# A change to a kernel

A Trainium2 kernel in raw Bass. Each change is traced through the code before it is run; then its result is given, and at the end why.

## The inputs

The reference program's inputs, by name, type and shape:

~~~text
x: float32 [64, 128, 128]
ctx_768: float32 [64, 77, 96]
L0_xattn_w_q: float32 [128, 1024]
L0_xattn_w_kv: float32 [96, 2048]
L0_xattn_w_out: float32 [1024, 128]
L0_xattn_b_out: float32 [128]
L0_ffn_router_w: float32 [8, 128]
L0_ffn_w1: float32 [8, 176, 128]
L0_ffn_w2: float32 [8, 128, 176]
L0_ffn_w3: float32 [8, 176, 128]
L0_ffn_sw1: float32 [176, 128]
L0_ffn_sw2: float32 [128, 176]
L0_ffn_sw3: float32 [176, 128]
~~~

## The kernel

This version passes the check below.

~~~python
import numpy as np
import concourse.bass as bass
from concourse import mybir
from contextlib import ExitStack
NB, NQ, D = 64, 128, 128
NK, DC = 77, 96
H, DH = 16, 64
E, I, TOPK = 8, 176, 2
GB = 4
NG = NB // GB
HK = H * NK
KR = 96
FU = (E + 1) * I
FC = -(-FU // 128)
FP = FC * 128
SP = [(0, 6), (6, 12), (12, 16)]
CP = [(0, GB), (GB, 34), (34, NB)]
OP = [(0, 6), (6, 11), (11, 16)]
GR = 16
EPS = 1e-5
VBOOST = 128.0
TINY = 2.0 ** -60
BIG = 3.0e38
def program(nc, x_d, ctx_d, wq_d, wk_d, wv_d, wo_d, bo_d, rw_d, w1_d, w3_d, w2_d, sel_d,
            ident_d, rank_d, out_d):
    F, R, HF, BF, U = (mybir.dt.float32, mybir.dt.float32r, mybir.dt.float16, mybir.dt.bfloat16,
                       mybir.dt.uint32)
    ACT, ALU, AX = mybir.ActivationFunctionType, mybir.AluOpType, mybir.AxisListType
    ds = bass.ds
    stack = ExitStack()
    with stack:
        def sb(name, shape, dt=F):
            return stack.enter_context(nc.sbuf_tensor(name, shape, dt))
        def bank(name):
            return stack.enter_context(nc.psum_tensor(name, [128, 512], F))
        def sem(name):
            return stack.enter_context(nc.semaphore(name))
        X = sb("X", [128, NB, D])
        ctx_rows = sb("ctx_raw", [128, NB * NK])
        a_hi = sb("a_hi", [128, H * D], R)
        a_lo = sb("a_lo", [128, H * D], R)
        wv_hi = sb("wv_hi", [DC, H * DH], R)
        wv_lo = sb("wv_lo", [DC, H * DH], R)
        wo = sb("wo", [128, 8, D])
        cg_hi = sb("cg_hi", [DC, GB * NK], R)
        cg_lo = sb("cg_lo", [DC, GB * NK], R)
        cv_hi = sb("cv_hi", [DC, 2, NK], R)
        cv_lo = sb("cv_lo", [DC, 2, NK], R)
        xln = sb("xln", [128, 2, D])
        xT = sb("xT", [128, 2, NQ])
        P = sb("P", [128, 2, HK])
        v_hi = sb("v_hi", [KR, 2, H, DH + 1], HF)
        v_lo = sb("v_lo", [KR, 2, H, DH + 1], HF)
        O = sb("O", [128, 2, H * DH])
        OT = sb("OT", [128, 2, 8, NQ])
        xb = sb("xb", [128, 2, D])
        bo = sb("bo", [128, D])
        top = sb("top", [128, 2, H])
        rec = sb("rec", [128, 2, H])
        bn = sb("bn", [128, 6])
        mv = sb("mv", [128, 2, 2])
        ve = sb("ve", [128, 1])
        rstd = sb("rstd", [128, 2])
        half = sb("half", [128, 4])
        ident = sb("ident", [128, 128])
        w1_hi = sb("w1_hi", [128, FP], R)
        w1_lo = sb("w1_lo", [128, FP], R)
        w3_hi = sb("w3_hi", [128, FP], R)
        w3_lo = sb("w3_lo", [128, FP], R)
        rw = sb("rw", [128, E])
        rw_hi = sb("rw_hi", [128, E], R)
        rw_lo = sb("rw_lo", [128, E], R)
        sel = sb("sel", [128, FP], BF)
        amax = sb("amax", [128, 4])
        amall = sb("amall", [128, 4])
        sc = sb("sc", [128, 8])
        rank = sb("rank", [128, GB, E])
        gT = sb("gT", [128, 2 * GB * NQ], BF)
        NT = GB * NQ
        LAG = 3
        HS, HP = 3, LAG
        with ExitStack() as phase_a:
            def early(name, shape, dt=F):
                return phase_a.enter_context(nc.sbuf_tensor(name, shape, dt))
            G = early("G", [128, 2 * GB, H, NK])
            pt_hi = early("pt_hi", [128, 2, H * NQ], HF)
            pt_lo = early("pt_lo", [128, 2, H * NQ], HF)
        silu = sb("silu", [128, 2, NT])
        gated = sb("gated", [128, 2, NT])
        hid = sb("hid", [128, HS + 1, NT])
        hid_hi = sb("hid_hi", [128, HP + 1, NT], R)
        hid_lo = sb("hid_lo", [128, HP + 1, NT], R)
        w2_hi = sb("w2_hi", [128, FP], R)
        w2_lo = sb("w2_lo", [128, FP], R)
        ctx_raw = ctx_rows[0:DC, :]
        wq_raw = O[0:DH, :, :].rearrange("p a n -> p (a n)")
        wk_raw = OT[0:DH, :, :, :].rearrange("p a c n -> p (a c n)")
        P_flat = P[:, :, :].rearrange("p a n -> p (a n)")
        wv_raw, wo_raw = P_flat[0:DC, 0:H * DH], P_flat[:, H * DH:2 * H * DH]
        w1_raw = pt_hi[:, :, :].rearrange("p a n -> p (a n)").bitcast(F)
        w3_raw = pt_lo[:, :, :].rearrange("p a n -> p (a n)").bitcast(F)
        G_flat = G[:, :, :, :].rearrange("p b h k -> p (b h k)")
        w2_raw = hid[:, :, :].rearrange("p c n -> p (c n)")[:, 0:FP]
        x2T_hi, x2T_lo = a_hi, a_lo
        x2 = ctx_rows[:, 0:NT].rearrange("p (b n) -> p b n", b=GB)
        gate_rows = ctx_rows[:, NT:2 * NT].rearrange("p (b n) -> p b n", b=GB)
        lgT = ctx_rows[0:E, 2 * NT:3 * NT]
        small = ctx_rows[:, 3 * NT:4 * NT]
        y_T = OT[:, 1, :, :].rearrange("p c n -> p (c n)")[:, 0:NT]
        SB = [bank(f"S{p}") for p in range(3)]
        QB = [bank(f"Q{p}") for p in range(2)]
        WB = [bank(f"W{p}") for p in range(3)]
        names = ("ld_x0 ld_x1 ld_x2 ld_ctx0 ld_ctx1 ld_ctx2 ld_qk0 ld_qk1 ld_wv ld_wo ld_w1 ld_w3 ld_rw ld_id ld_sel ld_w2 ld_bo "
                 "ld_rank st_out amax_zero amax_done amax_all scale_step wv_lo_done wo_done a_mm a_hi_done a_lo_done wv_hi_done "
                 "w1_hi_done w3_hi_done w2_hi_done w2_lo_done rw_hi_done w_lo_done half_set ones_set pt_zero "
                 "s_S s_V s_G s_O s_PT s_T s_out s_xT "
                 "a_G a_Vhi a_exp a_PThi a_T a_xT a_cg a_cv "
                 "d_max d_sub d_Vlo d_rec d_On d_PTlo d_res d_bn d_aggr d_xln d_cg d_cv p_ve p_rstd p_xb "
                 "b_x2T b_lgT b_lg b_gT b_a b_b b_g b_y b_yt "
                 "c_x2hi c_lgT c_gT c_silu c_hid c_yT r_hid v_x2lo v_bn v_aggr v_x2 v_gate v_step v_gated v_hid v_out q_rstd q_ve gt_zero").split()
        s = {n: sem(n) for n in names}
        FIRST, LOOP0, LOOP1, LAST = -GB, GB, NB - 2 * GB, NB + 1
        HEAD = NB - GB
        def on(t, lo, hi):
            return not isinstance(t, int) or lo <= t < hi
        def at_slot(t, *which):
            return isinstance(t, int) and t in which
        def wait(eng, name, value):
            if not isinstance(value, int) or value > 0:
                eng.wait_ge(s[name], value)
        def apart(eng):
            eng.nop(nofuse=True)
        def buffer(c, n):
            return c % n if c < FC - 1 else n
        def past(g, c, n):
            return FC * g + (0 if c == FC - 1 else c - n + (c >= n))
        def slots(eng, slot):
            for t in range(FIRST, LOOP0):
                slot(t, t % GB)
            with eng.Fori(1, LOOP1 // GB) as g:
                for j in range(GB):
                    slot(g * GB + j, j)
            for t in range(LOOP1, LAST + 1):
                slot(t, t % GB)
        def q_bank(j, c):
            return (5 * j + (0, 1, 3, 4)[c]) % 2
        def misc(g):
            return WB[0] if isinstance(g, int) and g == 0 else QB[1]
        def x_bank(j):
            return (5 * j + 2) % 2
        block = stack.enter_context(nc.Block())
        @block.sync
        def _(sp):
            for k, (lo, hi) in enumerate(((0, 4), (4, H))):
                sp.dma_start(wk_raw[:, lo * DC:hi * DC], wk_d[:, lo * DC:hi * DC]).then_inc(s[f"ld_qk{k}"], 16)
                sp.dma_start(wq_raw[:, lo * D:hi * D], wq_d[:, lo * D:hi * D]).then_inc(s[f"ld_qk{k}"], 16)
            for k, (lo, hi) in enumerate(CP):
                sp.dma_start(ctx_raw[:, lo * NK:hi * NK], ctx_d[:, lo * NK:hi * NK]).then_inc(s[f"ld_ctx{k}"], 16)
                if k == 0:
                    sp.dma_start(wv_raw, wv_d).then_inc(s["ld_wv"], 16)
            sp.dma_start(w1_raw[:, 0:FP], w1_d).then_inc(s["ld_w1"], 16)
            sp.dma_start(w3_raw[:, 0:FP], w3_d).then_inc(s["ld_w3"], 16)
            sp.dma_start(X[:, 0:GB, :], x_d[:, 0:GB, :]).then_inc(s["ld_x0"], 16)
            sp.dma_start(ident[:, :], ident_d).then_inc(s["ld_id"], 16)
            sp.dma_start(bo[:, :], bo_d).then_inc(s["ld_bo"], 16)
            sp.dma_start(rw[:, :], rw_d).then_inc(s["ld_rw"], 16)
            sp.dma_start(wo_raw, wo_d).then_inc(s["ld_wo"], 16)
            sp.dma_start(X[:, GB:2 * GB, :], x_d[:, GB:2 * GB, :]).then_inc(s["ld_x1"], 16)
            sp.dma_start(X[:, 2 * GB:, :], x_d[:, 2 * GB:, :]).then_inc(s["ld_x2"], 16)
            sp.dma_start(rank[:, :, :], rank_d).then_inc(s["ld_rank"], 16)
            sp.wait_ge(s["s_S"], 3 * HEAD)
            sp.dma_start(w2_raw, w2_d).then_inc(s["ld_w2"], 16)
            with sp.Fori(0, NG) as g:
                sp.wait_ge(s["v_out"], g + 1)
                sp.dma_start(out_d[:, ds(g * GB, GB), :], X[:, ds(g * GB, GB), :]).then_inc(s["st_out"], 16)
            sp.wait_ge(s["st_out"], 16 * NG)
        @block.gpsimd
        def _(pool):
            pool.dma_start(sel[:, :], sel_d).then_inc(s["ld_sel"], 16)
            pool.memset(half[:, :], -0.5).then_inc(s["half_set"], 1)
            pool.memset(amax[:, :], 0.0).then_inc(s["amax_zero"], 1)
            pool.memset(v_lo[:, :, :, :], 0.0).then_inc(s["ones_set"], 1)
            pool.memset(v_hi[:, :, :, :], 1.0).then_inc(s["ones_set"], 1)
            pool.wait_ge(s["amax_done"], 4)
            nc.gpsimd.partition_all_reduce(amall[:, :], amax[:, :], 128, bass.bass_isa.ReduceOp.max).then_inc(s["amax_all"], 1)
            pool.wait_ge(s["ld_bo"], 16)
            pool.wait_ge(s["half_set"], 1)
            def spread(g):
                pool.wait_ge(s["v_aggr"], g + 1)
                apart(pool)
                pool.tensor_scalar(small[:, 12:12 + GB], small[:, 1:2 * GB:2], EPS, 1.0, ALU.add, ALU.mult).then_inc(s["q_ve"], 1)
                pool.wait_ge(s["q_ve"], g + 1)
                pool.tensor_tensor(small[:, 8:8 + GB], small[:, 12:12 + GB], half[:, :], ALU.pow).then_inc(s["q_rstd"], 1)
            def slot(t, j):
                if on(t, -2, NB - 2):
                    wait(pool, "d_aggr", t + 3)
                    apart(pool)
                    pool.tensor_scalar(ve[:, 0:1], mv[:, j % 2, 1:2], EPS, 1.0, ALU.add, ALU.mult).then_inc(s["p_ve"], 1)
                    pool.wait_ge(s["p_ve"], t + 3)
                    pool.tensor_tensor(rstd[:, j % 2:j % 2 + 1], ve[:, 0:1], half[:, 0:1], ALU.pow).then_inc(s["p_rstd"], 1)
                if on(t, 1, NB + 1):
                    if isinstance(t, int):
                        pool.wait_ge(s[("ld_x0", "ld_x1", "ld_x2")[min((t - 1) // GB, 2)]], 16)
                    if at_slot(t, LOOP0 - 1):
                        pool.wait_ge(s["ld_x2"], 16)
                    wait(pool, "d_res", t - 2)
                    k = (j + 1) % 2
                    pool.tensor_tensor(xb[:, k:k + 1, :], X[:, ds(t - 1, 1), :], bo[:, :].rearrange("p (a n) -> p a n", a=1),
                                       ALU.add).then_inc(s["p_xb"], 1)
                if at_slot(t, HEAD):
                    spread(0)
            slots(pool, slot)
            def group(g, more):
                for c in range(FC):
                    pool.wait_ge(s["c_hid"], FC * g + c + 1)
                    k = buffer(c, HP)
                    pool.tensor_tensor(hid_lo[:, k, :], hid[:, buffer(c, HS), :], hid_hi[:, k, :].bitcast(F),
                                       ALU.subtract).then_inc(s["r_hid"], 1)
                    if more and c == 0:
                        spread(g + 1)
            group(0, True)
            with pool.Fori(1, NG - 1) as g:
                group(g, True)
            group(NG - 1, False)
        @block.scalar
        def _(act):
            for q in range(4):
                act.wait_ge(s["a_mm"], q + 1)
                act.activation(a_hi[0:DC, q * 512:(q + 1) * 512], [*SB, QB[0]][q][0:DC, :], ACT.Copy,
                               scale=DH ** -0.5).then_inc(s["a_hi_done"], 1)
            def x2_high(g):
                act.wait_ge(s["b_x2T"], g + 1)
                wait(act, "b_b", FC * (g - 1))
                apart(act)
                act.activation(x2T_hi[:, ds(g % 2 * NT, NT)], misc(g)[:, :], ACT.Copy).then_inc(s["c_x2hi"], 1)
            def logits_out(g):
                act.wait_ge(s["b_lgT"], g + 1)
                act.activation(lgT, misc(g)[0:E, :], ACT.Copy).then_inc(s["c_lgT"], 1)
            def gates_out(g):
                act.wait_ge(s["b_gT"], g + 1)
                apart(act)
                act.activation(gT[:, ds(g % 2 * NT, NT)], misc(g)[:, :], ACT.Copy).then_inc(s["c_gT"], 1)
            def slot(t, j):
                def context_high(t):
                    if isinstance(t, int):
                        act.wait_ge(s["ld_ctx0" if t == FIRST else "ld_ctx1"], 16)
                        if t == 0:
                            act.wait_ge(s["ld_ctx2"], 16)
                    wait(act, "s_G", 4 * (t + 4))
                    apart(act)
                    act.activation(cg_hi[:, :], ctx_raw[:, ds((t + 4) * NK, GB * NK)], ACT.Copy).then_inc(s["a_cg"], 1)
                if at_slot(t, FIRST):
                    context_high(t)
                if on(t, -1, NB - 1):
                    wait(act, "s_V", 2 * t)
                    apart(act)
                    act.activation(cv_hi[:, (j + 1) % 2, :], ctx_raw[:, ds((t + 1) * NK, NK)], ACT.Copy).then_inc(s["a_cv"], 1)
                def v_high(k):
                    wait(act, "s_V", 2 * t + k + 1)
                    if k == 0:
                        wait(act, "s_O", 3 * (t - 1))
                    act.activation(v_hi[0:NK, j % 2, 8 * k:8 * k + 8, 0:DH],
                                   WB[k][0:NK, :].rearrange("p (h n) -> p h n", h=8), ACT.Copy).then_inc(s["a_Vhi"], 1)
                def exps(p):
                    lo, hi = SP[p]
                    wait(act, "d_sub", 3 * t + p + 1)
                    act.activation(P[:, j % 2, lo * NK:hi * NK], P[:, j % 2, lo * NK:hi * NK], ACT.Exp).then_inc(s["a_exp"], 1)
                def g_out(k):
                    wait(act, "s_G", 4 * (t + 4) + k + 1)
                    if k == 0 and j == 0:
                        wait(act, "s_S", 3 * t)
                    half_ = (t // GB + 1) % 2 if isinstance(t, int) else ((t + 4) // GB) % 2
                    apart(act)
                    act.activation(G[:, ds(half_ * GB, GB), 4 * j + k, :],
                                   WB[(2, 0, 1, 0)[k]][:, 0:GB * NK].rearrange("p (b n) -> p b n", b=GB),
                                   ACT.Copy).then_inc(s["a_G"], 1)
                def pt_high(c):
                    wait(act, "s_PT", 4 * t + c + 1)
                    if c == 0:
                        wait(act, "s_O", 3 * (t - 1))
                        if at_slot(t, 0, 1):
                            act.wait_ge(s["pt_zero"], 1)
                    act.activation(pt_hi[0:NK, j % 2, c * 512:(c + 1) * 512], QB[q_bank(j, c)][0:NK, :],
                                   ACT.Copy).then_inc(s["a_PThi"], 1)
                def oT(k):
                    wait(act, "s_T", 2 * (t - 1) + k + 1)
                    wait(act, "s_out", t - 2)
                    act.activation(OT[:, (j + 1) % 2, 4 * k:4 * k + 4, :],
                                   WB[1 + k][:, :].rearrange("p (c n) -> p c n", c=4), ACT.Copy).then_inc(s["a_T"], 1)
                now, gon, old = on(t, 0, NB), on(t, FIRST, NB - GB), on(t, 1, NB + 1)
                if now:
                    v_high(0); v_high(1); exps(0); exps(1)
                if gon:
                    g_out(0)
                if now:
                    exps(2)
                if now:
                    pt_high(0)
                if gon:
                    g_out(1)
                if now:
                    pt_high(1)
                if gon:
                    g_out(2)
                if on(t, -1, NB - 1):
                    wait(act, "s_xT", t + 2)
                    wait(act, "s_S", 3 * t)
                    act.activation(xT[:, (j + 1) % 2, :], QB[x_bank(j)][:, 0:NQ], ACT.Copy).then_inc(s["a_xT"], 1)
                if gon:
                    g_out(3)
                if on(t + 1, FIRST, NB - GB) and j == GB - 1:
                    context_high(t + 1)
                if old:
                    oT(0); oT(1)
                if now:
                    pt_high(2); pt_high(3)
                if at_slot(t, HEAD + 2):
                    x2_high(0)
                if at_slot(t, HEAD + 3):
                    logits_out(0)
                if at_slot(t, HEAD + 4):
                    act.wait_ge(s["ld_w2"], 16)
                    act.wait_ge(s["s_S"], 3 * NB)
                    act.activation(w2_hi[:, :], w2_raw, ACT.Copy).then_inc(s["w2_hi_done"], 1)
                if at_slot(t, FIRST, FIRST + 1):
                    w, hi, raw = (("w1", w1_hi, w1_raw), ("w3", w3_hi, w3_raw))[t - FIRST]
                    act.wait_ge(s["ld_" + w], 16)
                    act.activation(hi[:, :], raw[:, 0:FP], ACT.Copy).then_inc(s[w + "_hi_done"], 1)
                if at_slot(t, FIRST + 2):
                    act.wait_ge(s["ld_rw"], 16)
                    act.activation(rw_hi[:, :], rw[:, :], ACT.Copy).then_inc(s["rw_hi_done"], 1)
                    act.wait_ge(s["scale_step"], 7)
                    act.wait_ge(s["ld_wv"], 16)
                    act.activation(wv_hi[:, :], wv_raw, ACT.Copy, scale=sc[0:DC, 4:5]).then_inc(s["wv_hi_done"], 1)
                    act.wait_ge(s["ld_wo"], 16)
                    act.activation(wo[:, :, :], wo_raw.rearrange("p (c n) -> p c n", c=8), ACT.Copy,
                                   scale=sc[:, 5:6]).then_inc(s["wo_done"], 1)
            slots(act, slot)
            def chunk(g, c):
                act.wait_ge(s["b_a"], FC * g + c + 1)
                wait(act, "v_gated", FC * g + max(c - 1, 0))
                act.activation(silu[:, c % 2, :], SB[c % 2][:, :], ACT.Silu).then_inc(s["c_silu"], 1)
            def hid_high(g, c):
                act.wait_ge(s["v_hid"], FC * g + c + 1)
                wait(act, "b_y", past(g, c, HP))
                act.activation(hid_hi[:, buffer(c, HP), :], hid[:, buffer(c, HS), :], ACT.Copy).then_inc(s["c_hid"], 1)
            def result_out(g):
                act.wait_ge(s["b_y"], FC * (g + 1))
                act.activation(y_T, WB[2][:, :], ACT.Copy).then_inc(s["c_yT"], 1)
            def group(g, more):
                for c in range(FC):
                    if c == LAG and (not isinstance(g, int) or g > 0):
                        result_out(g - 1)
                    chunk(g, c)
                    if more and c == 12:
                        gates_out(g + 1)
                    if c > 0:
                        hid_high(g, c - 1)
                    elif not isinstance(g, int) or g > 0:
                        hid_high(g - 1, FC - 1)
                    if more and c == 5:
                        x2_high(g + 1)
                    if more and c == 6:
                        logits_out(g + 1)
            gates_out(0)
            group(0, True)
            with act.Fori(1, NG - 1) as g:
                group(g, True)
            group(NG - 1, False)
            hid_high(NG - 1, FC - 1)
            result_out(NG - 1)
        @block.vector
        def _(dve):
            for q in range(4):
                dve.wait_ge(s["a_hi_done"], q + 1)
                dve.scalar_tensor_tensor(a_lo[0:DC, q * 512:(q + 1) * 512], [*SB, QB[0]][q][0:DC, :], DH ** -0.5,
                                         a_hi[0:DC, q * 512:(q + 1) * 512].bitcast(F), ALU.mult,
                                         ALU.subtract).then_inc(s["a_lo_done"], 1)
            def scales():
                dve.wait_ge(s["amax_zero"], 1)
                for k, (name, of) in enumerate((("ctx0", 0), ("wv", 3), ("ctx1", 1), ("ctx2", 2))):
                    dve.wait_ge(s["ld_" + name], 16)
                    data = wv_raw if of == 3 else ctx_raw[:, CP[of][0] * NK:CP[of][1] * NK]
                    dve.tensor_reduce(amax[0:DC, of:of + 1], data, AX.X, ALU.max,
                                      apply_absolute_value=True).then_inc(s["amax_done"], 1)
                dve.wait_ge(s["amax_all"], 1)
                dve.tensor_reduce(sc[:, 0:1], amall[:, 0:3], AX.X, ALU.max).then_inc(s["scale_step"], 1)
                dve.tensor_copy(sc[:, 1:2], amall[:, 3:4]).then_inc(s["scale_step"], 1)
                dve.wait_ge(s["scale_step"], 2)
                dve.tensor_scalar(sc[:, 0:2], sc[:, 0:2], TINY, None, ALU.max).then_inc(s["scale_step"], 1)
                dve.wait_ge(s["scale_step"], 3)
                dve.tensor_scalar(sc[:, 2:4].bitcast(U), sc[:, 0:2].bitcast(U), 0x7F800000, None,
                                  ALU.bitwise_and).then_inc(s["scale_step"], 1)
                dve.wait_ge(s["scale_step"], 4)
                dve.tensor_scalar(sc[:, 5:6], sc[:, 2:3], sc[:, 3:4], 1.0 / VBOOST, ALU.mult, ALU.mult).then_inc(s["scale_step"], 1)
                dve.reciprocal(sc[:, 6:8], sc[:, 2:4]).then_inc(s["scale_step"], 1)
                dve.wait_ge(s["scale_step"], 6)
                dve.tensor_scalar(sc[:, 4:5], sc[:, 6:7], sc[:, 7:8], VBOOST, ALU.mult, ALU.mult).then_inc(s["scale_step"], 1)
            steps = []
            def step(ins, g):
                ins.then_inc(s["v_step"], 1)
                steps.append(1)
                dve.wait_ge(s["v_step"], g * STEPS + len(steps))
            STEPS = 16
            def moments(g):
                for i in range(GB):
                    dve.bn_stats(small[:, 16 + 6 * i:22 + 6 * i],
                                 X[:, ds(g * GB + i, 1), :].rearrange("p a n -> p (a n)")).then_inc(s["v_bn"], 1)
                dve.wait_ge(s["v_bn"], GB * (g + 1))
                apart(dve)
                for i in range(GB):
                    last = dve.bn_aggr(small[:, 2 * i:2 * i + 2], small[:, 16 + 6 * i:22 + 6 * i])
                last.then_inc(s["v_aggr"], 1)
            def norm(g):
                wait(dve, "b_x2T", g)
                dve.wait_ge(s["v_aggr"], g + 1)
                dve.wait_ge(s["q_rstd"], g + 1)
                for i in range(GB):
                    last = dve.tensor_scalar(x2[:, i:i + 1, :], X[:, ds(g * GB + i, 1), :], small[:, 2 * i:2 * i + 1],
                                             small[:, 8 + i:9 + i], ALU.subtract, ALU.mult)
                last.then_inc(s["v_x2"], 1)
            def x2_low(g):
                dve.wait_ge(s["c_x2hi"], g + 1)
                dve.tensor_tensor(x2T_lo[:, ds(g % 2 * NT, NT)], misc(g)[:, :], x2T_hi[:, ds(g % 2 * NT, NT)].bitcast(F),
                                  ALU.subtract).then_inc(s["v_x2lo"], 1)
            at = [64 + 32 * i for i in range(8)]
            tile = lambda n: small[:, at[n]:at[n] + GB * E].rearrange("p (b e) -> p b e", e=E)
            lg, eq, pick, pick2, rest, part, down = (tile(n) for n in range(7))
            bf = small[:, at[7]:at[7] + GB * E // 2].bitcast(BF).rearrange("p (b e) -> p b e", e=E)
            best, best_rank = small[:, 48:48 + GB], small[:, 52:52 + GB]
            hi, mid, lo = (gate_rows[:, :, GR * n:GR * n + E] for n in range(3))
            def wide(tiles):
                return tiles.unsqueeze(2).broadcast_to([128, GB, E])
            def largest(of, into, g):
                step(dve.tensor_reduce(best, of, AX.X, ALU.max), g)
                step(dve.tensor_tensor(eq, of, wide(best), ALU.is_equal), g)
                step(dve.tensor_tensor(eq, eq, rank[:, :, :], ALU.mult), g)
                step(dve.tensor_reduce(best_rank, eq, AX.X, ALU.max), g)
                step(dve.tensor_tensor(into, eq, wide(best_rank), ALU.is_equal), g)
            def gates_first(g):
                steps.clear()
                dve.wait_ge(s["b_lg"], g + 1)
                step(dve.tensor_copy(lg, misc(g)[:, 0:GB * E].rearrange("p (b e) -> p b e", e=E)), g)
                largest(lg, pick, g)
            def gates_second(g):
                step(dve.scalar_tensor_tensor(rest, pick, -BIG, lg, ALU.mult, ALU.add), g)
                largest(rest, pick2, g)
            def gates_high(g):
                step(dve.tensor_tensor(pick, pick, pick2, ALU.add), g)
                step(dve.tensor_tensor(pick, pick, lg, ALU.mult), g)
                wait(dve, "b_gT", g)
                if isinstance(g, int) and g == 0:
                    dve.wait_ge(s["gt_zero"], 2)
                step(dve.tensor_copy(bf, pick), g)
                step(dve.tensor_copy(hi, bf), g)
                assert len(steps) == STEPS
            def gates_low(g):
                dve.tensor_tensor(part, pick, hi, ALU.subtract).then_inc(s["v_gate"], 1)
                dve.wait_ge(s["v_gate"], 5 * g + 1)
                dve.tensor_copy(bf, part).then_inc(s["v_gate"], 1)
                dve.wait_ge(s["v_gate"], 5 * g + 2)
                dve.tensor_copy(mid, bf).then_inc(s["v_gate"], 1)
                dve.wait_ge(s["v_gate"], 5 * g + 3)
                dve.tensor_tensor(down, part, mid, ALU.subtract).then_inc(s["v_gate"], 1)
                dve.wait_ge(s["v_gate"], 5 * g + 4)
                dve.tensor_copy(lo, down).then_inc(s["v_gate"], 1)
            def slot(t, j):
                def context_low(t):
                    wait(dve, "a_cg", (t + 8) // GB)
                    dve.tensor_tensor(cg_lo[:, :], ctx_raw[:, ds((t + 4) * NK, GB * NK)], cg_hi[:, :].bitcast(F),
                                      ALU.subtract).then_inc(s["d_cg"], 1)
                if at_slot(t, FIRST):
                    context_low(t)
                def piece_max(p):
                    lo, hi = SP[p]
                    wait(dve, "s_S", 3 * t + p + 1)
                    dve.tensor_reduce(top[:, j % 2, lo:hi], SB[p][:, 0:(hi - lo) * NK].rearrange("p (h k) -> p h k", k=NK),
                                      AX.X, ALU.max).then_inc(s["d_max"], 1)
                def piece_sub(p):
                    lo, hi = SP[p]
                    wait(dve, "d_max", 3 * t + p + 1)
                    if p == 0:
                        wait(dve, "s_PT", 4 * (t - 1))
                        if at_slot(t, 0, 1):
                            dve.wait_ge(s["wv_lo_done"], 1)
                            dve.wait_ge(s["wo_done"], 1)
                    dve.tensor_tensor(P[:, j % 2, lo * NK:hi * NK].rearrange("p (h k) -> p h k", k=NK),
                                      SB[p][:, 0:(hi - lo) * NK].rearrange("p (h k) -> p h k", k=NK),
                                      top[:, j % 2, lo:hi].unsqueeze(2).broadcast_to([128, hi - lo, NK]),
                                      ALU.subtract).then_inc(s["d_sub"], 1)
                def v_low(k):
                    wait(dve, "a_Vhi", 2 * t + k + 1)
                    dve.tensor_tensor(v_lo[0:NK, j % 2, 8 * k:8 * k + 8, 0:DH],
                                      WB[k][0:NK, :].rearrange("p (h n) -> p h n", h=8),
                                      v_hi[0:NK, j % 2, 8 * k:8 * k + 8, 0:DH], ALU.subtract).then_inc(s["d_Vlo"], 1)
                def piece(p):
                    lo, hi = OP[p]
                    return SB[p][:, 0:(hi - lo) * (DH + 1)].rearrange("p (h n) -> p h n", n=DH + 1)
                def sums(p):
                    lo, hi = OP[p]
                    wait(dve, "s_O", 3 * (t - 1) + p + 1)
                    dve.reciprocal(rec[:, (j + 1) % 2, lo:hi].unsqueeze(2), piece(p)[:, :, DH:DH + 1]).then_inc(s["d_rec"], 1)
                def normed(p):
                    lo, hi = OP[p]
                    wait(dve, "d_rec", 3 * (t - 1) + p + 1)
                    wait(dve, "s_T", 2 * (t - 2))
                    dve.tensor_tensor(O[:, (j + 1) % 2, lo * DH:hi * DH].rearrange("p (h n) -> p h n", n=DH),
                                      piece(p)[:, :, 0:DH],
                                      rec[:, (j + 1) % 2, lo:hi].unsqueeze(2).broadcast_to([128, hi - lo, DH]),
                                      ALU.mult).then_inc(s["d_On"], 1)
                def pt_low(c):
                    wait(dve, "a_PThi", 4 * t + c + 1)
                    dve.tensor_tensor(pt_lo[0:NK, j % 2, c * 512:(c + 1) * 512], QB[q_bank(j, c)][0:NK, :],
                                      pt_hi[0:NK, j % 2, c * 512:(c + 1) * 512], ALU.subtract).then_inc(s["d_PTlo"], 1)
                if on(t, 0, NB):
                    piece_max(0); piece_max(1); piece_sub(0); piece_max(2); piece_sub(1); piece_sub(2)
                if on(t, -1, NB - 1):
                    wait(dve, "p_rstd", t + 2)
                    wait(dve, "s_xT", t)
                    k = (j + 1) % 2
                    dve.tensor_scalar(xln[:, k:k + 1, :], X[:, ds(t + 1, 1), :], mv[:, k, 0:1], rstd[:, k:k + 1],
                                      ALU.subtract, ALU.mult).then_inc(s["d_xln"], 1)
                if on(t, 0, NB):
                    v_low(0); v_low(1)
                if on(t, 1, NB + 1):
                    sums(0); sums(1); normed(0); sums(2); normed(1); normed(2)
                if on(t, 0, NB):
                    pt_low(0); pt_low(1)
                if on(t, 2, NB + 2):
                    wait(dve, "s_out", t - 1)
                    wait(dve, "p_xb", t - 1)
                    dve.tensor_tensor(X[:, ds(t - 2, 1), :], WB[2][:, 0:D].rearrange("p (a n) -> p a n", a=1),
                                      xb[:, j % 2:j % 2 + 1, :], ALU.add).then_inc(s["d_res"], 1)
                if on(t, -1, NB - 1):
                    wait(dve, "a_cv", t + 2)
                    dve.tensor_tensor(cv_lo[:, (j + 1) % 2, :], ctx_raw[:, ds((t + 1) * NK, NK)],
                                      cv_hi[:, (j + 1) % 2, :].bitcast(F), ALU.subtract).then_inc(s["d_cv"], 1)
                if on(t, -2, NB - 2):
                    if isinstance(t, int):
                        dve.wait_ge(s[("ld_x0", "ld_x1", "ld_x2")[min((t + 2) // GB, 2)]], 16)
                    if at_slot(t, LOOP0 - 1):
                        dve.wait_ge(s["ld_x2"], 16)
                    dve.bn_stats(bn[:, :], X[:, ds(t + 2, 1), :].rearrange("p a n -> p (a n)")).then_inc(s["d_bn"], 1)
                    dve.wait_ge(s["d_bn"], t + 3)
                    apart(dve)
                    dve.bn_aggr(mv[:, j % 2, :], bn[:, :]).then_inc(s["d_aggr"], 1)
                if on(t + 1, FIRST, NB - GB) and j == GB - 1:
                    context_low(t + 1)
                if at_slot(t, HEAD):
                    dve.memset(gate_rows[:, :, :], 0.0).then_inc(s["gt_zero"], 1)
                    moments(0)
                    dve.wait_ge(s["gt_zero"], 1)
                    dve.memset(gate_rows[:, :, E:E + 1], 1.0).then_inc(s["gt_zero"], 1)
                if at_slot(t, HEAD + 1):
                    norm(0)
                if on(t, 0, NB):
                    pt_low(2); pt_low(3)
                if at_slot(t, HEAD + 2):
                    x2_low(0)
                if at_slot(t, HEAD + 4):
                    dve.wait_ge(s["ld_rank"], 16)
                    gates_first(0)
                    gates_second(0)
                if at_slot(t, FIRST):
                    scales()
                if at_slot(t, FIRST + 2):
                    dve.wait_ge(s["wv_hi_done"], 1)
                    dve.scalar_tensor_tensor(wv_lo[:, :], wv_raw, sc[0:DC, 4:5], wv_hi[:, :].bitcast(F), ALU.mult,
                                             ALU.subtract).then_inc(s["wv_lo_done"], 1)
                if at_slot(t, FIRST + 3):
                    for w, hi, lo, raw in (("w1", w1_hi, w1_lo, w1_raw), ("w3", w3_hi, w3_lo, w3_raw)):
                        dve.wait_ge(s[w + "_hi_done"], 1)
                        dve.tensor_tensor(lo[:, :], raw[:, 0:FP], hi[:, :].bitcast(F), ALU.subtract).then_inc(s["w_lo_done"], 1)
                    dve.wait_ge(s["rw_hi_done"], 1)
                    dve.tensor_tensor(rw_lo[:, :], rw[:, :], rw_hi[:, :].bitcast(F), ALU.subtract).then_inc(s["w_lo_done"], 1)
                    dve.wait_ge(s["w_lo_done"], 3)
                    dve.memset(pt_hi[64:KR, :, :], 0.0)
                    dve.memset(pt_lo[64:KR, :, :], 0.0).then_inc(s["pt_zero"], 1)
            slots(dve, slot)
            def chunk(g, c):
                dve.wait_ge(s["c_silu"], FC * g + c + 1)
                dve.wait_ge(s["b_g"], FC * g + c + 1)
                wait(dve, "v_hid", FC * g + max(c - 1, 0))
                dve.tensor_tensor(gated[:, c % 2, :], WB[c % 2][:, :], silu[:, c % 2, :], ALU.mult).then_inc(s["v_gated"], 1)
                dve.wait_ge(s["v_gated"], FC * g + c + 1)
                dve.wait_ge(s["b_b"], FC * g + c + 1)
                wait(dve, "r_hid", past(g, c, HS))
                dve.tensor_tensor(hid[:, buffer(c, HS), :], (SB[2], QB[0])[c % 2][:, :], gated[:, c % 2, :], ALU.mult).then_inc(s["v_hid"], 1)
            def group(g, more):
                for c in range(FC):
                    chunk(g, c)
                    if more and c == 0:
                        moments(g + 1)
                    if more and c == 2:
                        norm(g + 1)
                    if c == LAG and (not isinstance(g, int) or g > 0):
                        result(g - 1)
                    if more and c == 5:
                        x2_low(g + 1)
                    if more and c == 7:
                        gates_first(g + 1)
                    if more and c == 8:
                        gates_second(g + 1)
                    if more and c == 9:
                        gates_high(g + 1)
                    if more and c == 10:
                        gates_low(g + 1)
            def result(g):
                dve.wait_ge(s["b_yt"], g + 1)
                dve.tensor_tensor(X[:, ds(g * GB, GB), :], QB[1][:, :].rearrange("p (b n) -> p b n", b=GB),
                                  X[:, ds(g * GB, GB), :], ALU.add).then_inc(s["v_out"], 1)
            gates_high(0)
            gates_low(0)
            dve.wait_ge(s["w2_hi_done"], 1)
            dve.wait_ge(s["s_O"], 3 * NB)
            dve.tensor_tensor(w2_lo[:, :], w2_raw, w2_hi[:, :].bitcast(F), ALU.subtract).then_inc(s["w2_lo_done"], 1)
            dve.wait_ge(s["w2_lo_done"], 1)
            group(0, True)
            with dve.Fori(1, NG - 1) as g:
                group(g, True)
            group(NG - 1, False)
            result(NG - 1)
        @block.tensor
        def _(pe):
            for q in range(4):
                pe.wait_ge(s["ld_qk0" if q == 0 else "ld_qk1"], 32)
                for i in range(4):
                    h = 4 * q + i
                    last = pe.matmul([*SB, QB[0]][q][0:DC, i * D:(i + 1) * D], wk_raw[:, h * DC:(h + 1) * DC],
                                     wq_raw[:, h * D:(h + 1) * D], start=True, stop=True)
                last.then_inc(s["a_mm"], 1)
            pe.wait_ge(s["a_lo_done"], 4)
            def three(out, w_hi, w_lo, m_hi, m_lo):
                pe.matmul(out, w_hi, m_hi, start=True, stop=False)
                pe.matmul(out, w_hi, m_lo, start=False, stop=False)
                return pe.matmul(out, w_lo, m_hi, start=False, stop=True)
            def x2_turn(g):
                pe.wait_ge(s["v_x2"], g + 1)
                wait(pe, "v_out", g - 1)
                for i in range(GB):
                    last = pe.transpose(misc(g)[:, i * NQ:(i + 1) * NQ], x2[:, i, :], ident[:, :])
                last.then_inc(s["b_x2T"], 1)
            def logits(g):
                pe.wait_ge(s["v_x2lo"], g + 1)
                at = ds(g % 2 * NT, NT)
                three(misc(g)[0:E, :], rw_hi[:, :], rw_lo[:, :], x2T_hi[:, at], x2T_lo[:, at]).then_inc(s["b_lgT"], 1)
            def logits_turn(g):
                pe.wait_ge(s["c_lgT"], g + 1)
                apart(pe)
                for i in range(GB):
                    last = pe.transpose(misc(g)[:, i * E:(i + 1) * E], lgT[:, i * NQ:(i + 1) * NQ], ident[0:E, 0:E])
                last.then_inc(s["b_lg"], 1)
            def gates_turn(g):
                pe.wait_ge(s["v_gate"], 5 * g + 5)
                for i in range(GB):
                    last = pe.transpose(misc(g)[:, i * NQ:(i + 1) * NQ], gate_rows[:, i, :], ident[:, :])
                last.then_inc(s["b_gT"], 1)
            def slot(t, j):
                def scores():
                    wait(pe, "a_xT", t + 1)
                    wait(pe, "a_G", 4 * (t - j) + 16)
                    half_ = (t // GB) % 2 if isinstance(t, int) else (t // GB) % 2
                    for p, (lo, hi) in enumerate(SP):
                        wait(pe, "d_On", 3 * (t - 2) + p + 1)
                        pe.matmul(SB[p][:, 0:(hi - lo) * NK], xT[:, j % 2, :],
                                  G_flat[:, ds((half_ * GB + j) * HK + lo * NK, (hi - lo) * NK)],
                                  start=True, stop=True).then_inc(s["s_S"], 1)
                def values(k):
                    wait(pe, "d_cv", t + 1)
                    if k == 0 and at_slot(t, HEAD + 3):
                        pe.wait_ge(s["v_x2lo"], 1)
                    if k == 0:
                        wait(pe, "a_G", 4 * (t + 4) if on(t, FIRST, NB - GB) else 4 * (NB - GB))
                    else:
                        wait(pe, "a_T", 2 * (t - 2) + 1)
                    if at_slot(t, 0):
                        pe.wait_ge(s["wv_lo_done"], 1)
                        pe.wait_ge(s["a_G"], 16)
                    cols = slice(k * 512, (k + 1) * 512)
                    three(WB[k][0:NK, :], cv_hi[:, j % 2, :], cv_lo[:, j % 2, :], wv_hi[:, cols],
                          wv_lo[:, cols]).then_inc(s["s_V"], 1)
                def g_piece(k):
                    if k == 0:
                        wait(pe, "d_cg", (t + 8) // GB)
                        wait(pe, "a_T", 2 * (t - 2) + 2)
                        wait(pe, "a_G", 4 * (t + 4))
                    elif k < 3:
                        if on(t, 0, NB):
                            wait(pe, "d_Vlo", 2 * t + k)
                    else:
                        wait(pe, "a_G", 4 * (t + 4) + 2)
                    h = 4 * j + k
                    three(WB[(2, 0, 1, 0)[k]][:, 0:GB * NK], a_hi[0:DC, h * D:(h + 1) * D], a_lo[0:DC, h * D:(h + 1) * D],
                          cg_hi[:, :], cg_lo[:, :]).then_inc(s["s_G"], 1)
                def pv(p):
                    lo, hi = OP[p]
                    b = (j + 1) % 2
                    if on(t, 0, NB):
                        wait(pe, "d_sub", 3 * t + p + 1)
                    else:
                        wait(pe, "d_On", 3 * (t - 2) + p + 1)
                    if p == 0:
                        wait(pe, "d_PTlo", 4 * t)
                        wait(pe, "d_Vlo", 2 * t)
                        if at_slot(t, 1):
                            pe.wait_ge(s["ones_set"], 2)
                    for i, h in enumerate(range(lo, hi)):
                        out = SB[p][:, i * (DH + 1):(i + 1) * (DH + 1)]
                        ph, pl = (w[0:KR, b, h * NQ:(h + 1) * NQ] for w in (pt_hi, pt_lo))
                        pe.matmul(out, ph, v_hi[:, b, h, :], start=True, stop=False)
                        pe.matmul(out, ph, v_lo[:, b, h, :], start=False, stop=False)
                        last = pe.matmul(out, pl, v_hi[:, b, h, :], start=False, stop=True)
                    last.then_inc(s["s_O"], 1)
                def p_turn(c):
                    wait(pe, "a_exp", 3 * t + (1, 2, 2, 3)[c])
                    if c < 3:
                        wait(pe, "d_PTlo", 4 * t + (-1, 0, 2)[c])
                    elif on(t, -1, NB - 1):
                        wait(pe, "a_xT", t + 2)
                    else:
                        wait(pe, "d_PTlo", 4 * t + 1)
                    for i in range(4):
                        h = 4 * c + i
                        last = pe.transpose(QB[q_bank(j, c)][0:NK, i * NQ:(i + 1) * NQ],
                                            P[:, j % 2, h * NK:(h + 1) * NK], ident[:, :])
                    last.then_inc(s["s_PT"], 1)
                def o_turn(k):
                    wait(pe, "d_On", 3 * (t - 1) + k + 2)
                    if k == 0:
                        if on(t, FIRST, NB - GB):
                            wait(pe, "a_G", 4 * (t + 4) + 3)
                        elif on(t, 0, NB):
                            wait(pe, "d_Vlo", 2 * t + 2)
                        else:
                            wait(pe, "a_T", 2 * (t - 2) + 1)
                    else:
                        wait(pe, "d_res", t - 1)
                    for i in range(4):
                        c = 4 * k + i
                        last = pe.transpose(WB[1 + k][:, i * NQ:(i + 1) * NQ], O[:, (j + 1) % 2, c * 128:(c + 1) * 128], ident[:, :])
                    last.then_inc(s["s_T"], 1)
                def project():
                    wait(pe, "a_T", 2 * (t - 1))
                    if on(t, FIRST, NB - GB):
                        wait(pe, "a_G", 4 * (t + 4) + 1)
                    if at_slot(t, 2):
                        pe.wait_ge(s["wo_done"], 1)
                    for c in range(8):
                        last = pe.matmul(WB[2][:, 0:D], OT[:, j % 2, c, :], wo[:, c, :], start=(c == 0), stop=(c == 7))
                    last.then_inc(s["s_out"], 1)
                now, gon, old = on(t, 0, NB), on(t, FIRST, NB - GB), on(t, 1, NB + 1)
                if now:
                    scores(); values(0); values(1)
                if gon:
                    g_piece(0)
                if old:
                    pv(0); pv(1); pv(2)
                if now:
                    p_turn(0)
                if gon:
                    g_piece(1)
                if now:
                    p_turn(1)
                if gon:
                    g_piece(2)
                if on(t, 2, NB + 2):
                    project()
                if on(t, -1, NB - 1):
                    wait(pe, "d_xln", t + 2)
                    if at_slot(t, -1):
                        pe.wait_ge(s["ld_id"], 16)
                    wait(pe, "d_PTlo", 4 * t + 1)
                    pe.transpose(QB[x_bank(j)][:, 0:NQ], xln[:, (j + 1) % 2, :], ident[:, :]).then_inc(s["s_xT"], 1)
                if gon:
                    g_piece(3)
                if old:
                    o_turn(0); o_turn(1)
                if now:
                    p_turn(2); p_turn(3)
                if at_slot(t, HEAD + 2, HEAD + 3):
                    pe.wait_ge(s["d_Vlo"], 2 * t + 1)
                    (x2_turn, logits)[t - HEAD - 2](0)
                if at_slot(t, HEAD + 4):
                    logits_turn(0)
            slots(pe, slot)
            def up(g, c):
                at, cols = ds(g % 2 * NT, NT), slice(c * 128, (c + 1) * 128)
                before = FC * g + max(c - 1, 0)
                wait(pe, "c_silu", before)
                three(SB[c % 2][:, :], w1_hi[:, cols], w1_lo[:, cols], x2T_hi[:, at], x2T_lo[:, at]).then_inc(s["b_a"], 1)
                if c == 0:
                    pe.wait_ge(s["c_gT"], g + 1)
                wait(pe, "v_gated", before)
                pe.matmul(WB[c % 2][:, :], sel[:, cols], gT[:, at], start=True, stop=True).then_inc(s["b_g"], 1)
                wait(pe, "v_hid", before)
                three((SB[2], QB[0])[c % 2][:, :], w3_hi[:, cols], w3_lo[:, cols], x2T_hi[:, at], x2T_lo[:, at]).then_inc(s["b_b"], 1)
            def down(g, c):
                pe.wait_ge(s["r_hid"], FC * g + c + 1)
                if c == 0:
                    wait(pe, "c_yT", g)
                k, cols, first, final = buffer(c, HP), slice(c * 128, (c + 1) * 128), c == 0, c == FC - 1
                pe.matmul(WB[2][:, :], w2_hi[:, cols], hid_hi[:, k, :], start=first, stop=False)
                pe.matmul(WB[2][:, :], w2_hi[:, cols], hid_lo[:, k, :], start=False, stop=False)
                pe.matmul(WB[2][:, :], w2_lo[:, cols], hid_hi[:, k, :], start=False, stop=final).then_inc(s["b_y"], 1)
            def result_turn(g):
                pe.wait_ge(s["c_yT"], g + 1)
                for i in range(GB):
                    last = pe.transpose(QB[1][:, i * NQ:(i + 1) * NQ], y_T[:, i * D:(i + 1) * D], ident[:, :])
                last.then_inc(s["b_yt"], 1)
            def group(g, more):
                for c in range(FC):
                    up(g, c)
                    if more and c == 12:
                        gates_turn(g + 1)
                    if c >= LAG:
                        down(g, c - LAG)
                    elif not isinstance(g, int) or g > 0:
                        down(g - 1, FC - LAG + c)
                    if c == LAG and (not isinstance(g, int) or g > 0):
                        result_turn(g - 1)
                    if more and c == 5:
                        x2_turn(g + 1)
                    if more and c == 6:
                        logits(g + 1)
                    if more and c == 7:
                        logits_turn(g + 1)
            pe.wait_ge(s["w_lo_done"], 3)
            pe.wait_ge(s["ld_sel"], 16)
            pe.wait_ge(s["d_PTlo"], 4 * NB)
            pe.wait_ge(s["a_T"], 2 * NB)
            pe.wait_ge(s["d_On"], 3 * NB)
            pe.wait_ge(s["d_res"], NB)
            gates_turn(0)
            pe.wait_ge(s["w2_lo_done"], 1)
            group(0, True)
            with pe.Fori(1, NG - 1) as g:
                group(g, True)
            group(NG - 1, False)
            for c in range(FC - LAG, FC):
                down(NG - 1, c)
            result_turn(NG - 1)
def kernel(x, ctx_768, L0_xattn_w_q, L0_xattn_w_kv, L0_xattn_w_out, L0_xattn_b_out, L0_ffn_router_w,
           L0_ffn_w1, L0_ffn_w2, L0_ffn_w3, L0_ffn_sw1, L0_ffn_sw2, L0_ffn_sw3):
    import concourse.bacc as bacc
    from concourse.bass_utils import run_bass_kernel_spmd
    f = np.float32
    x, ctx = np.asarray(x), np.asarray(ctx_768)
    wq, wkv, wout, bout = (np.asarray(a) for a in (L0_xattn_w_q, L0_xattn_w_kv, L0_xattn_w_out, L0_xattn_b_out))
    w1, w2, w3 = (np.asarray(a) for a in (L0_ffn_w1, L0_ffn_w2, L0_ffn_w3))
    sw1, sw2, sw3 = (np.asarray(a) for a in (L0_ffn_sw1, L0_ffn_sw2, L0_ffn_sw3))
    inner = H * DH
    pad = np.zeros((FP - FU, D), f)
    sel = np.zeros((128, FP), f)
    for part in range(3):
        for e in range(E + 1):
            if e < E or part == 0:
                sel[part * GR + e, e * I:(e + 1) * I] = 1.0
    rank = np.broadcast_to(np.arange(E, 0, -1, dtype=f), (128, GB, E))
    arrays = {
        "x": x.transpose(1, 0, 2),
        "ctxT": ctx.transpose(2, 0, 1).reshape(DC, NB * NK),
        "wqT": wq.reshape(D, H, DH).transpose(2, 1, 0).reshape(DH, H * D),
        "wkT": wkv[:, :inner].reshape(DC, H, DH).transpose(2, 1, 0).reshape(DH, H * DC),
        "wv": wkv[:, inner:],
        "wo": wout.reshape(8, 128, D).transpose(1, 0, 2).reshape(128, 8 * D),
        "bo": np.broadcast_to(bout, (128, D)),
        "rwT": np.asarray(L0_ffn_router_w).T,
        "w1T": np.concatenate([w1.reshape(E * I, D), sw1, pad]).T,
        "w3T": np.concatenate([w3.reshape(E * I, D), sw3, pad]).T,
        "w2": np.concatenate([w2.transpose(0, 2, 1).reshape(E * I, D), sw2.T, pad]).reshape(FC, 128, D).transpose(1, 0, 2),
        "sel": sel, "ident": np.eye(128, dtype=f), "rank": rank,
    }
    arrays = {n: np.ascontiguousarray(a) for n, a in arrays.items()}
    nc = bacc.Bacc("TRN2", target_bir_lowering=False, num_devices=1)
    ins = [nc.dram_tensor(n + "_in", a.shape, mybir.dt.from_np(a.dtype), kind="ExternalInput").ap() for n, a in arrays.items()]
    out = nc.dram_tensor("y_out", (128, NB, D), mybir.dt.float32, kind="ExternalOutput").ap()
    program(nc, *ins, out)
    got = run_bass_kernel_spmd(nc, [{n + "_in": a for n, a in arrays.items()}], core_ids=[0])
    return got.results[0]["y_out"].transpose(1, 0, 2)
~~~

## The check

Each version is built for the chip and then run in the instruction-level simulator with its race detector on. The run must end, and the outputs must be finite and agree with the reference within bounds. A version can fail by a data race, a semaphore race, a deadlock, NaN or inf, wrong values, a read of memory that it has not written, or a refusal by the build. The simulator fills memory that was never written with NaN and refuses most reads of bytes that still belong to an earlier tile.

## Change 1, to the kernel above

~~~diff
--- before.py
+++ after.py
@@ -183,7 +183,6 @@
             pool.memset(v_hi[:, :, :, :], 1.0).then_inc(s["ones_set"], 1)
             pool.wait_ge(s["amax_done"], 4)
             nc.gpsimd.partition_all_reduce(amall[:, :], amax[:, :], 128, bass.bass_isa.ReduceOp.max).then_inc(s["amax_all"], 1)
-            pool.wait_ge(s["ld_bo"], 16)
             pool.wait_ge(s["half_set"], 1)
             def spread(g):
                 pool.wait_ge(s["v_aggr"], g + 1)
@@ -198,9 +197,17 @@
                     pool.tensor_scalar(ve[:, 0:1], mv[:, j % 2, 1:2], EPS, 1.0, ALU.add, ALU.mult).then_inc(s["p_ve"], 1)
                     pool.wait_ge(s["p_ve"], t + 3)
                     pool.tensor_tensor(rstd[:, j % 2:j % 2 + 1], ve[:, 0:1], half[:, 0:1], ALU.pow).then_inc(s["p_rstd"], 1)
+                if at_slot(t, FIRST + 3):
+                    pool.wait_ge(s["w_lo_done"], 2)
+                    pool.wait_ge(s["p_rstd"], 2)
+                    pool.memset(w1_raw[64:KR, :], 0.0).then_inc(s["pt_zero"], 1)
+                    pool.memset(w3_raw[64:KR, :], 0.0).then_inc(s["pt_zero"], 1)
+                    pool.wait_ge(s["pt_zero"], 2)
                 if on(t, 1, NB + 1):
                     if isinstance(t, int):
                         pool.wait_ge(s[("ld_x0", "ld_x1", "ld_x2")[min((t - 1) // GB, 2)]], 16)
+                    if at_slot(t, 1):
+                        pool.wait_ge(s["ld_bo"], 16)
                     if at_slot(t, LOOP0 - 1):
                         pool.wait_ge(s["ld_x2"], 16)
                     wait(pool, "d_res", t - 2)
@@ -279,7 +286,7 @@
                     if c == 0:
                         wait(act, "s_O", 3 * (t - 1))
                         if at_slot(t, 0, 1):
-                            act.wait_ge(s["pt_zero"], 1)
+                            act.wait_ge(s["pt_zero"], 2)
                     act.activation(pt_hi[0:NK, j % 2, c * 512:(c + 1) * 512], QB[q_bank(j, c)][0:NK, :],
                                    ACT.Copy).then_inc(s["a_PThi"], 1)
                 def oT(k):
@@ -326,9 +333,10 @@
                     w, hi, raw = (("w1", w1_hi, w1_raw), ("w3", w3_hi, w3_raw))[t - FIRST]
                     act.wait_ge(s["ld_" + w], 16)
                     act.activation(hi[:, :], raw[:, 0:FP], ACT.Copy).then_inc(s[w + "_hi_done"], 1)
-                if at_slot(t, FIRST + 2):
+                if at_slot(t, FIRST + 1):
                     act.wait_ge(s["ld_rw"], 16)
                     act.activation(rw_hi[:, :], rw[:, :], ACT.Copy).then_inc(s["rw_hi_done"], 1)
+                if at_slot(t, FIRST + 2):
                     act.wait_ge(s["scale_step"], 7)
                     act.wait_ge(s["ld_wv"], 16)
                     act.activation(wv_hi[:, :], wv_raw, ACT.Copy, scale=sc[0:DC, 4:5]).then_inc(s["wv_hi_done"], 1)
@@ -563,19 +571,16 @@
                     gates_second(0)
                 if at_slot(t, FIRST):
                     scales()
+                if at_slot(t, FIRST + 1, FIRST + 2):
+                    w, hi, lo, raw = (("w1", w1_hi, w1_lo, w1_raw), ("w3", w3_hi, w3_lo, w3_raw))[t - FIRST - 1]
+                    dve.wait_ge(s[w + "_hi_done"], 1)
+                    dve.tensor_tensor(lo[:, :], raw[:, 0:FP], hi[:, :].bitcast(F), ALU.subtract).then_inc(s["w_lo_done"], 1)
                 if at_slot(t, FIRST + 2):
+                    dve.wait_ge(s["rw_hi_done"], 1)
+                    dve.tensor_tensor(rw_lo[:, :], rw[:, :], rw_hi[:, :].bitcast(F), ALU.subtract).then_inc(s["w_lo_done"], 1)
                     dve.wait_ge(s["wv_hi_done"], 1)
                     dve.scalar_tensor_tensor(wv_lo[:, :], wv_raw, sc[0:DC, 4:5], wv_hi[:, :].bitcast(F), ALU.mult,
                                              ALU.subtract).then_inc(s["wv_lo_done"], 1)
-                if at_slot(t, FIRST + 3):
-                    for w, hi, lo, raw in (("w1", w1_hi, w1_lo, w1_raw), ("w3", w3_hi, w3_lo, w3_raw)):
-                        dve.wait_ge(s[w + "_hi_done"], 1)
-                        dve.tensor_tensor(lo[:, :], raw[:, 0:FP], hi[:, :].bitcast(F), ALU.subtract).then_inc(s["w_lo_done"], 1)
-                    dve.wait_ge(s["rw_hi_done"], 1)
-                    dve.tensor_tensor(rw_lo[:, :], rw[:, :], rw_hi[:, :].bitcast(F), ALU.subtract).then_inc(s["w_lo_done"], 1)
-                    dve.wait_ge(s["w_lo_done"], 3)
-                    dve.memset(pt_hi[64:KR, :, :], 0.0)
-                    dve.memset(pt_lo[64:KR, :, :], 0.0).then_inc(s["pt_zero"], 1)
             slots(dve, slot)
             def chunk(g, c):
                 dve.wait_ge(s["c_silu"], FC * g + c + 1)
~~~

### Trace

1. The hunks, in order.
   - Pool setup: `pool.wait_ge(s["ld_bo"], 16)` goes.
   - Pool slot t = FIRST+3 = -1: waits on `w_lo_done` 2 and `p_rstd` 2, memsets of `w1_raw[64:KR, :]` and `w3_raw[64:KR, :]` with one `pt_zero` each, and a wait for 2.
   - Pool slot t = 1: the `ld_bo` wait returns.
   - Scalar: `pt_high` waits `pt_zero` 2; `rw_hi` moves from t = -2 to t = -3.
   - Vector: `w1_lo` moves to t = -3, `w3_lo` and `rw_lo` to t = -2. The t = -1 block goes, with its `w_lo_done` 3 wait and two memsets.

2. `ld_bo`. The only reader of `bo` is the `xb` add under `on(t, 1, NB + 1)`. Its first trip is t = 1, an integer in the prologue (t = -4..3), so `at_slot(t, 1)` is true there and the wait precedes the add. Later adds follow it in the Pool program. Nothing else used that wait; `half_set` keeps its own.

3. Extent and legality of the memsets. `pt_hi` is [128, 2, 2048] fp16, 8192 bytes per partition, so its fp32 view `w1_raw` is [128, 2048]. Slice 64:96 covers all 2048 words, hence both slots of `pt_hi`, the same bytes as the old `pt_hi[64:KR, :, :]`; likewise `pt_lo`. An fp32 zero is two fp16 zeros. The operands are in SBUF, which Pool may write; the Trainium skill's GPSIMD page lists memset among its operations. Rows 77..95, which `pv` reads through `w[0:KR, ...]` and no copy fills, are therefore still written.

4. Can a memset overwrite raw weights still being read? FU = 9*176 = 1584, FC = 13, FP = 1664. DVE increments `w_lo_done` to 1 after reading `w1_raw`, to 2 after `w3_raw`, to 3 after `rw`. Pool waits for 2, so both raw reads by DVE are over. Each followed a wait on `w1_hi_done` or `w3_hi_done`, so the Scalar reads of the same bytes are over too, and behind them the loads, through `ld_w1` and `ld_w3`. All 128 partitions of the raw buffers are covered.

5. Does wait 2 have ambiguous increments? All three come from DVE, a strict FIFO in the Trainium skill's tensor engine page, with w1, w3, rw in program order. The second is always `w3_lo`. A value of 3 only says more. `pt_zero` gets two increments from Pool alone, and the waiters ask for the full 2, so no partial count can release them. The Pool's own `p_rstd` 2 wait counts t = -2 and t = -1, which both precede it.

6. Who writes rows 64..76 after the memset? Scalar `pt_high` at t = 0 and 1, c = 0, waits `pt_zero` 2 first; its later pieces follow on the same queue. DVE `pt_low` no longer has its own memset before it. It waits `a_PThi` 4t+c+1, reached only after Scalar passed `pt_zero` 2, so both memsets are behind it. PE `pv` at t = 1 waits `d_PTlo` 4, behind that. Rows 0..63, not memset, hold raw weights: Scalar's write at t = 0 comes after `pt_zero` 2, which came after `w_lo_done` 2, so the DVE reads are ordered; `pt_low` follows its own DVE read of `w3_raw` in order and through the same chain.

7. Scalar's moved `rw_hi`. At t = -3 it follows `w3_hi` and waits `ld_rw` 16. The sync queue issues that load after w1, w3, x0, id and bo with no wait in front, so it arrives whatever the engines do. The wv and wo work remains at t = -2 and `scale_step` 7 comes from DVE at t = -4.

8. Deadlock, run by hand.
   - t = -4: DVE does `context_low`, then `scales`; Pool answers `amax_all` before its slots. Scalar drains g pieces, then `w1_hi`.
   - t = -3: DVE waits `w1_hi_done`, made at Scalar t = -4. Scalar makes `w3_hi`, `rw_hi`.
   - t = -2: DVE does `bn_aggr` (`d_aggr` 1), then `w3_lo` and `rw_lo` on signals of Scalar t = -3, then `wv_lo` on Scalar t = -2, which needs only g pieces and `scale_step`.
   - t = -1: DVE `xln` waits `p_rstd` 1 from Pool t = -2, then reaches `d_aggr` 2. Pool makes `p_rstd` 2, finds `w_lo_done` at least 2 from DVE t = -2, and clears.
   - t = 0: Scalar `pt_high` waits `pt_zero` 2, which needs nothing of t = 0. DVE then runs `pt_low`, and `d_aggr` 3 frees Pool.
   No arrow goes back from the memsets to t = 0.

9. The removed `w_lo_done` 3 wait on DVE. Is `rw_lo` visible to `logits(0)` at HEAD+3 = 63? PE's own `w_lo_done` 3 wait stands later, before the group loop. But `logits(0)` waits `v_x2lo` 1, a DVE instruction many slots after `rw_lo`, and completion on DVE goes in FIFO order; between them DVE waits `p_rstd` and others that pass around through Pool after `d_aggr`, itself a later DVE instruction. `rw_hi` is seen through `rw_hi_done` on DVE before `rw_lo`. `w1_lo` and `w3_lo` have PE's wait of 3. Closed.

10. Pool neighbours. The instruction before the memsets is the `pow` on `rstd`, in other bytes and waited; the next is at t = 0, after `pt_zero` 2, in other bytes. The skill warns that the Q7 cores are not ordered against each other, but no Pool instruction reads the cleared rows. The late tiles that share those addresses (`w2_lo` over `pt_hi`) are written after `s_O` 3*NB, beyond PE's last `pt` read and hence the memsets.

11. Names in the DVE tuple: index t-FIRST-1 gives 0 at -3 and 1 at -2. Each weight is split once, and `pt_zero` has no producer left on DVE. The riskiest new access is the Pool memset of `pt_hi`/`pt_lo` while they double as weight staging; `pool.wait_ge(s["w_lo_done"], 2)` closes the front and `act.wait_ge(s["pt_zero"], 2)` the back. The forecast is that the version passes.

Verdict before the run: it passes the check (chance of passing: 90 in 100).

### Result

The version passed the check.

## Why change 1 passed

A near version failed with a data race:

~~~text
RaceCondition: Serialization hazard (Pool instruction with Q7 core 4 writing SBUF partitions 64-79 then Pool instruction with Q7 core 0 writing SBUF partitions 64-79): the earlier instruction is Pool instruction #16 and engine Pool is only synchronized with Pool instructions through #15 when the current instruction issues; two Q7 cores both reading, or both writing, the same 16 SBUF partitions at the same time can corrupt data and hang the Pool engine (seen on trn2 hardware). Make the Pool engine wait for the earlier instruction's completion before it issues the current one.
Earlier instruction:
[cut]
~~~

From that version to this one:

~~~diff
--- before.py
+++ after.py
@@ -200,6 +200,8 @@
                 if at_slot(t, FIRST + 3):
                     pool.wait_ge(s["w_lo_done"], 2)
-                    pool.memset(w1_raw[64:KR, :], 0.0)
+                    pool.wait_ge(s["p_rstd"], 2)
+                    pool.memset(w1_raw[64:KR, :], 0.0).then_inc(s["pt_zero"], 1)
                     pool.memset(w3_raw[64:KR, :], 0.0).then_inc(s["pt_zero"], 1)
+                    pool.wait_ge(s["pt_zero"], 2)
                 if on(t, 1, NB + 1):
                     if isinstance(t, int):
@@ -285,5 +287,5 @@
                         wait(act, "s_O", 3 * (t - 1))
                         if at_slot(t, 0, 1):
-                            act.wait_ge(s["pt_zero"], 1)
+                            act.wait_ge(s["pt_zero"], 2)
                     act.activation(pt_hi[0:NK, j % 2, c * 512:(c + 1) * 512], QB[q_bank(j, c)][0:NK, :],
                                    ACT.Copy).then_inc(s["a_PThi"], 1)
~~~

The place most likely to break is on the Pool queue itself: the memsets start at partition 64, and the `pow` into `rstd` stands just before them. Cores count from the operand's start. In the `pow`, which starts at 0, core 4 writes partitions 64-79. In `w1_raw[64:KR, :]`, core 0 does. Different bytes do not help: the message forbids two cores both writing, or both reading, the same 16 partitions at once, "seen on trn2 hardware". That rule comes from the message. The GPSIMD page adds that consecutive Pool instructions are no barrier between cores.

The near version had only `pool.wait_ge(s["w_lo_done"], 2)` there, which says nothing of the `pow`. Its message has Pool synchronized through #15 and names #16. The `p_ve` wait covers the `tensor_scalar`, so #16 is likely the `pow` at t = -1, with the first memset as the later instruction; the pair itself is cut. `pool.wait_ge(s["p_rstd"], 2)` waits for exactly that `pow`: t = -2 gives 1, t = -1 gives 2.

The two memsets share a start, so core 0 writes 64-79 and core 1 writes 80-95 in both. `pool.wait_ge(s["pt_zero"], 2)` orders both before the Pool work of t = 0, whose core 4 again serves 64-79. The near version plus the `p_rstd` wait alone was not run.

The trace in hindsight. Right outcome, but the deciding hazard was not identified. Step 5 counted the `p_rstd` wait correctly, and step 10 noted the `pow` as "in other bytes and waited"; neither said why that wait is needed. Step 10 dismissed the cores with "no Pool instruction reads the cleared rows", which tests stale reads, while the rule concerns two cores writing the same partitions, bytes apart or not. Step 11 named the weight staging as the riskiest access and `w_lo_done` 2 as its front; the near version kept that wait and still failed. Step 8's "needs only g pieces and `scale_step`" does not list `act.wait_ge(s["ld_wv"], 16)`, which also stands before `wv_hi`, but it holds in effect: `scales` waits for `ld_wv` before it makes `scale_step` 7, and the load itself has no blocking wait. The pass settles the simulator's verdict only.

To carry over. When a Pool instruction is added whose operand starts at another partition than its Pool neighbours', map each core to its partitions from that start, and find a completion wait between the two even where they touch different bytes.
